# A change to a kernel

A Trainium2 kernel in raw Bass. Each change is traced through the code before it is run; then its result is given, and at the end why.

## The inputs

From the reference program:

~~~python
kernel_name = 'mk_vit_tower_postln_d4_tok_img768_r4_96759a'
~~~

The reference program's inputs, by name, type and shape:

~~~text
x: float32 [64, 64, 64, 3]
L0_tok_W: float32 [768, 192]
L0_tok_b: float32 [192]
L0_tok_pos_emb: float32 [16, 192]
L0_attn_w_attn: float32 [192, 576]
L0_attn_b_attn: float32 [576]
L0_attn_w_proj: float32 [192, 192]
L0_attn_b_proj: float32 [192]
L0_attn_rel_emb: float32 [511, 16]
L0_ffn_W1: float32 [768, 192]
L0_ffn_b1: float32 [768]
L0_ffn_W2: float32 [192, 768]
L0_ffn_b2: float32 [192]
L0_ffn_s_gelu: float32 []
L0_ffn_s_out: float32 []
L1_attn_qkv_weight: float32 [576, 192]
L1_attn_proj_weight: float32 [192, 192]
L1_ffn_qkv_w: float32 [192, 2304]
L1_ffn_qkv_b: float32 [2304]
L1_ffn_q_norm_w: float32 [64]
L1_ffn_q_norm_b: float32 [64]
L1_ffn_k_norm_w: float32 [64]
L1_ffn_k_norm_b: float32 [64]
L1_ffn_wg_w: float32 [192, 10]
L1_ffn_wg0_w: float32 [192, 2]
L1_ffn_wg1_w: float32 [192, 2]
L1_ffn_proj_w: float32 [768, 192]
L1_ffn_proj_b: float32 [192]
L2_attn_qkv_w: float32 [576, 192]
L2_attn_qkv_b: float32 [576]
L2_attn_grassman_scale: float32 []
L2_attn_conv_w: float32 [12, 24]
L2_attn_conv_b: float32 [12]
L2_attn_proj_w: float32 [192, 192]
L2_attn_proj_b: float32 [192]
L2_ffn_Wg: float32 [192, 8]
L2_ffn_bg: float32 [8]
L2_ffn_W1: float32 [8, 192, 768]
L2_ffn_b1: float32 [8, 768]
L2_ffn_W2: float32 [8, 768, 192]
L2_ffn_b2: float32 [8, 192]
L3_attn_sp_w: float32 [16, 192]
L3_attn_sp_b: float32 [16]
L3_attn_in_w: float32 [576, 192]
L3_attn_in_b: float32 [576]
L3_attn_out_w: float32 [192, 192]
L3_attn_out_b: float32 [192]
L3_attn_qw: float32 []
L3_ffn_router_w: float32 [192, 8]
L3_ffn_w_gate: float32 [8, 192, 192]
L3_ffn_w_up: float32 [8, 192, 192]
L3_ffn_w_down: float32 [8, 192, 192]
L3_ffn_ws_gate: float32 [192, 768]
L3_ffn_ws_up: float32 [192, 768]
L3_ffn_ws_down: float32 [768, 192]
L3_ffn_sg_w: float32 [192, 1]
L3_ffn_sg_b: float32 [1]
~~~

## The kernel

This version passes the check below. Parts that the changes do not touch are left out, as marked.

~~~python
import concourse.bass as bass
from concourse import mybir
from concourse.alu_op_type import AluOpType as ALU
from contextlib import ExitStack
import math
import numpy as np
FP32 = mybir.dt.float32
FP32R = mybir.dt.float32r
BF16 = mybir.dt.bfloat16
U32 = mybir.dt.uint32
ACT = mybir.ActivationFunctionType
AX = mybir.AxisListType
# ... lines 13 to 18 stand in the diff
PAIRS = TILES // 2
H = 12
HD = D // H
WD = 64
KC = D // 2
KR = D - P
KB = KC + 1
GROUP = 32
NG = P // GROUP
FF = 768
FC = FF // P
E = 8
LN_EPS = 1e-5
BANK = 512
MAGIC = 1.5 * 2.0 ** 23
class Steps:
    def __init__(self, eng, sem, per=0, index=None, before=0):
        self.eng, self.sem, self.per, self.index, self.n, self.before = eng, sem, per, index, 0, before
    def link(self, ins):
        self.n += 1
        ins.then_inc(self.sem, 1)
        self.eng.wait_ge(self.sem, (0 if self.index is None else self.index * self.per) + self.n + self.before)
    def end(self):
        assert self.index is None or self.n == self.per, (self.n, self.per)
def spread(ap, n):
    return ap.unsqueeze(ap.ndim).to_broadcast(list(ap.shape) + [n])
def spread_mid(ap, n):
    return ap.unsqueeze(1).to_broadcast([ap.shape[0], n, ap.shape[1]])
# ... lines 47 to 52 left out
    for _ in range(3):
# ... lines 54 to 56 left out
def at_least(eng, s, value):
    if not (isinstance(value, int) and value <= 0):
        eng.wait_ge(s, value)
# ... lines 60 to 71 left out
def vit_tower(nc, I, out, stop=99):
    ctx = ExitStack()
    with ctx:
        def sb(name, shape, dt=FP32):
            return ctx.enter_context(nc.sbuf_tensor(name, shape, dt))
        scratch = ExitStack()
        def local(name, shape, dt=FP32):
            return scratch.enter_context(nc.sbuf_tensor(name, shape, dt))
        of_phase = []
        def sem(name):
            of_phase.append(nc.alloc_semaphore(name))
            return of_phase[-1]
        def lasting(name):
            return ctx.enter_context(nc.semaphore(name))
# ... lines 86 to 90 left out
        PS = ctx.enter_context(nc.psum_tensor("PS", [P, 8, BANK], FP32))
        X = sb("X", [P, TILES, D])
        XT = sb("XT", [KB, 2, TOKENS])
        ones = sb("ones", [1, P])
# ... lines 95 to 104 left out
        S, PT = sb("S", [P, H, GROUP]), sb("PT", [P, H, GROUP])
# ... lines 106 to 115 left out
        GL, GA, GB = (sb(n, [P, TILES, 14]) for n in ("GL", "GA", "GB"))
        top8 = sb("top8", [P, TILES, 8])
        topi = sb("topi", [P, TILES, 8], U32)
        topf = sb("topf", [P, TILES, 8])
        G = sb("G", [P, TILES, H])
# ... lines 121 to 128 stand in the diff
        def pack(name, stack, parts):
            src = I[name]
            rows, cols = src.shape
            full = stack.enter_context(nc.sbuf_tensor("w_" + name, [KB if name in in_two else rows, cols], FP32))
            landed_at = lasting("in_" + name)
# ... lines 134 to 145 left out
        def load(eng, name):
            full, rows, landed_at = packs[name]
            eng.dma_start(full[0:rows, :], I[name]).then_inc(landed_at, 16)
        def bias_rows(eng, names):
            at = 0
            for name in names:
                full, rows, landed_at = packs[name]
# ... lines 153 to 161 stand in the diff
            ("l3_qkv", (2, 3 * D + HD)), ("l3_proj", (2, D)), ("l3_gates", (2, E + 1))))
        (moe_b2,) = pack("moe_b2", ctx, (("moe_b2", (D,)),))
        ctx.callback(early.close)
        l0_qkv, l0_proj = pack("l0", early, (("l0_qkv", (2, 3 * D)), ("l0_proj", (2, D))))
        (ff_w1,) = pack("ff_w1", early, (("ff_w1", (2, FF)),))
# ... lines 167 to 173 left out
        def landed(eng, *names):
            for n in names:
                s = loaded[n]
                eng.wait_ge(s, 32 if any(s is packs[m][2] for m in in_two) else 16)
        def keep_warm(pe, n, bank=7):
            for _ in range(n):
                pe.matmul(PS[:, bank, 0:(H + 2) * GROUP], identb[:], mask_block[:], start=True, stop=True, skip_group_check=True)
        def own(eng, s, value):
            if isinstance(value, int):
                at_least(eng, s, value)
                return
            eng.wait_ge(s, value)
            eng.sem_inc(order, 1)
# ... lines 187 to 233 left out
                def turn(m):
                    if m == 0:
                        landed(pe, "ident")
                    pe.wait_ge(emb_added, m + 1)
                    for t in range(2):
                        for c in range(2):
                            last = pe.transpose(PS[0:KC, 4 + m, c * 2 * P + t * P:c * 2 * P + (t + 1) * P],
                                                X[:, 2 * m + t, c * KC:(c + 1) * KC], ident[:])
                    last.then_inc(emb_turned, 1)
# ... lines 243 to 266 left out
        def norm_and_transpose(name, transpose=True, split=None, loads=()):
# ... lines 268 to 335 left out
        def attention(name, wqkv, wproj, w_names, mask, causal_rel=False, head_norm=False, quantum=False):
# ... lines 337 to 343 left out
            QKV, VB, SB, QVB, YB, TB, OB = range(7)
# ... lines 345 to 678 left out
        def wide_attention():
# ... lines 680 to 687 left out
            k = {n: sem("wide_" + n) for n in ("qk", "v", "vcopy", "sq", "var", "scaled", "turned", "affine", "score", "expin",
                                               "expd", "pt", "pv", "yn", "yt", "ytc", "proj", "added", "dve", "token_high",
                                               "token_low")}
            choice = Gates("heads", w_gates, "w_gates", 14, "heads")
            HB = H * WD // 2
            def pair(ap, m):
                return ap[:, :, m * 2 * P:(m + 1) * 2 * P]
            with nc.Block() as block:
                @block.sync
                def _(sp):
                    load(sp, "l2")
                @block.gpsimd
# ... lines 700 to 706 stand in the diff
                    choice.tensor(pe, 5)
# ... lines 708 to 714 stand in the diff
                        return last
                    def project(i):
                        if i < TILES:
                            pe.wait_ge(k["token_low"], i // 2 + 1)
# ... lines 719 to 743 left out
                    for i in range(TILES):
                        pe.wait_ge(k["affine"], i * 4 + 4)
                        pe.wait_ge(k["vcopy"], i + 1)
                        pe.matmul(PS[:, 6, 0:H * GROUP], identb[:], mask_block[:, 0:H * GROUP], start=True, stop=False,
                                  skip_group_check=True)
                        for h in range(H):
                            for g in range(NG):
                                r = slice(g * GROUP, (g + 1) * GROUP)
                                for d in range(2):
                                    last = pe.matmul(PS[r, 6, h * GROUP:(h + 1) * GROUP], KW[r, i % 2, 2 * h + d, :],
                                                     KW[r, i % 2, 2 * H + 2 * h + d, :], start=False, stop=True,
                                                     skip_group_check=True)
# ... lines 756 to 772 left out
                def _(act):
# ... lines 774 to 781 left out
                    def affine(i):
                        if i < TILES:
                            act.wait_ge(k["turned"], i + 1)
                            for j in range(2):
                                for d in range(2):
                                    v = KW[:, i % 2].rearrange("p (j h d) n -> p j h d n", j=2, d=2)[:, j, :, d, :]
                                    act.activation(v, v, ACT.Identity, scale=w_affine[:, 4 * j + d:4 * j + d + 1],
                                                   bias=w_affine[:, 4 * j + 2 + d:4 * j + 3 + d]).then_inc(k["affine"], 1)
                    def values_out(i):
                        if i < TILES:
                            act.wait_ge(k["v"], i + 1)
                            at_least(act, k["pv"], i)
                            act.activation(VW[:].rearrange("p (b n) -> p b n", b=2), PS[:, 6:8, 0:HB],
                                           ACT.Copy).then_inc(k["vcopy"], 1)
                    def output_out(i):
                        act.wait_ge(k["yt"], i + 1)
                        at_least(act, k["proj"], i)
# ... lines 799 to 805 stand in the diff
                    affine(0)
                    square(1)
# ... lines 808 to 817 left out
                def _(dve):
                    st = Steps(dve, k["dve"])
                    def variance(i):
                        if i < TILES:
                            for j in range(2):
                                dve.wait_ge(k["sq"], 2 * i + j + 1)
                                hs = slice(j * H, (j + 1) * H)
                                dve.tensor_reduce(wv[:, hs], SW[:, j * 2 * HB:(j + 1) * 2 * HB].rearrange("p (h d) -> p h d", d=WD),
                                                  AX.X, ALU.add).then_inc(k["var"], 1)
# ... lines 827 to 846 left out
                    for i in range(TILES):
# ... lines 848 to 864 left out
                        dve.tensor_tensor(YW[:].rearrange("p (b h d) -> p b h d", b=2, d=WD),
                                          PS[:, 4:6, 0:HB].rearrange("p b (h d) -> p b h d", d=WD),
                                          spread(wi[:, 0:H].rearrange("p (b h) -> p b h", b=2), WD), ALU.mult).then_inc(k["yn"], 1)
                    add_output(TILES - 1)
                    dve.wait_ge(k["added"], TILES)
        def grassmann_attention():
            k = {n: sem("gr_" + n) for n in ("qk", "qkc", "v", "vc", "a", "perm", "dve", "ss", "root", "squares", "soon", "done",
                                             "mixsum", "pad", "dt", "dtc", "mixed", "expin", "expd", "pt", "pv", "yn", "yt",
                                             "ytc", "proj", "added", "dve2")}
            NP = H // 2
            NM = 2 * NP
# ... lines 876 to 885 stand in the diff
            w = local("qr_w", [P, NM, M])
            tail, sums, sign, step, den, root = (local("qr_" + n, [P, NM]) for n in ("tail", "sums", "sign", "step", "den", "root"))
            DT = local("DT", [KB, 2, TOKENS])
# ... lines 889 to 892 left out
            def turn_heads(eng, t, half):
                n = IMAGES // TILES
                eng.wait_ge(k["qkc"], t + 1)
                eng.dma_start(rows_in[half * IMAGES + t * n:half * IMAGES + (t + 1) * n].rearrange("b n c d -> b n (c d)"),
                              tok[:, t, half * D:(half + 1) * D]).then_inc(k["a"], 16)
# ... lines 898 to 905 left out
            MB, TB, OB = 4, 5, 6
            YB = (7, 0)
            with nc.Block() as block:
# ... lines 909 to 971 left out
                def _(act):
# ... lines 973 to 987 left out
                    act.wait_ge(k["done"], 1)
# ... lines 989 to 991 left out
                    for q in (2, 3):
                        act.wait_ge(k["dt"], q + 1)
                        act.activation(tokens_of(q), turned_squares(q), ACT.Copy, scale=l2_scale[0:KC, 0:1]).then_inc(k["dtc"], 1)
# ... lines 995 to 998 left out
                    def output_out(i):
                        act.wait_ge(k["yt"], i + 1)
                        at_least(act, k["proj"], i)
                        act.activation(YT[0:KC, :, :], PS[0:KC, TB, 0:2 * P].rearrange("p (c n) -> p c n", c=2),
                                       ACT.Copy).then_inc(k["ytc"], 1)
# ... lines 1004 to 1006 left out
                        if i > 0:
                            output_out(i - 1)
# ... lines 1009 to 1014 stand in the diff
                    pool.memset(DT[KC:KB, :, :], 1.0).then_inc(k["pad"], 1)
                    pool.wait_ge(k["pad"], 1)
                @block.sync
                def _(sp):
                    for t in range(TILES):
                        turn_heads(sp, t, 0)
# ... lines 1021 to 1026 stand in the diff
                    st.link(dve.memset(R[:], 0.0))
                    for n in range(M):
                        dve.memset(R[:, :, n, n], 1.0).then_inc(k["dve"], 1)
                    st.n += M
# ... lines 1031 to 1048 left out
                        dve.tensor_tensor(sums[:], tail[:], cj[:, :, 0], ALU.add).then_inc(k["ss"], 1)
# ... lines 1050 to 1083 left out
                    dve.sem_inc(k["done"], 1)
# ... lines 1085 to 1230 left out
                    def add(m):
                        dve.wait_ge(k["yq"], m + 1)
                        xm = X[:, 2 * m:2 * m + 2, :]
                        dve.scalar_tensor_tensor(xm, fy[:, m, :].rearrange("p (t d) -> p t d", t=2), sc[:, 3:4], xm,
                                                 ALU.mult, ALU.add).then_inc(k["done"], 1)
# ... lines 1236 to 1319 left out
        HALF_TILES = TILES // 2
        def hidden_product(pe, bank, wh, wl, columns, half):
            n = slice(half * BANK, (half + 1) * BANK)
            pe.matmul(PS[:, bank, :], wh[:, 0, columns], XH[:, 0, n], start=True, stop=False)
            pe.matmul(PS[:, bank, :], wh[:, 0, columns], XL[:, n], start=False, stop=False)
            pe.matmul(PS[:, bank, :], wh[:, 1, columns], XH[:, 1, n], start=False, stop=False)
            pe.matmul(PS[:, bank, :], wl[:, 0, columns], XH[:, 0, n], start=False, stop=False)
            return pe.matmul(PS[:, bank, :], wl[:, 1, columns], XH[:, 1, n], start=False, stop=True)
# ... lines 1328 to 1330 left out
        def load_first(sp, e, j, base):
            w1 = base["names"][0]
            sp.dma_start(raw1[j][:].unsqueeze(1), I[w1].rearrange("e p n -> p e n")[:, bass.ds(e, 1)]).then_inc(in1[j], 16)
        def load_second(sp, e, j, base):
            w2, n = base["names"][1], base["second"]
            sp.dma_start(raw2[j][:, 0:n].unsqueeze(1), I[w2].rearrange("e p n -> p e n")[:, bass.ds(e, 1)]).then_inc(in2[j], 16)
        def leading_first(act, i, j, k, parts, base):
            wh1 = parts[j][0]
            own(act, in1[j], (i + 1) * 16 + base["in"])
            act.activation(wh1[:].rearrange("p c n -> p (c n)"), raw1[j][:], ACT.Copy).then_inc(k["high_w"], 1)
        def split_first(pool, base, k, parts):
            with pool.Fori(0, base["sets"] // 2) as i:
                for j in range(2):
                    wh1, wl1 = parts[j]
                    own(pool, k["high_w"], i * 2 + j + 1)
                    pool.tensor_tensor(wl1[:].rearrange("p c n -> p (c n)"), raw1[j][:],
# ... lines 1347 to 1485 stand in the diff
            PAIRED = glu["sets"]
            NT, NW = 3, 4
            parts = [(local(f"glu_wh1_{j}", [P, 2, FF], FP32R), local(f"glu_wl1_{j}", [P, 2, FF], FP32R)) for j in range(2)]
            w2 = [raw2[j][:, 0:NW * D].rearrange("p (c n) -> p c n", n=D) for j in range(2)]
            sg = local("glu_sg", [P, 2, BANK])
            hF = local("glu_hf", [P, 2, NT, BANK])
            steps = [(j, half) for j in range(2) for half in range(2)]
            NS = len(steps)
            chunks_of = [((0, 0), (2, 2)), ((1, 1), (2, 3))]
            BANKS, SUMS = 4, 8
            with nc.Block() as block:
                @block.sync
                def _(sp):
                    with sp.Fori(1, PAIRED // 2) as i:
                        for j in range(2):
                            sp.wait_ge(k["low_w"], i * 2 + j - 1)
                            load_first(sp, i * 2 + j, j, glu)
                            sp.wait_ge(k["y"], i * (NS * BANKS) + 2 * BANKS * j - 3)
# ... lines 1504 to 1508 left out
                def _(pe):
                    choice.tensor(pe, 7)
                    pe.sem_inc(k["y"], BANKS + 1)
                    def turn(i, last_turn):
                        def hidden(n):
                            j, half = steps[n % NS]
                            if half == 0:
                                own(pe, k["low_w"], i * 2 + n // 2 + 1)
                            for u in range(NT):
                                own(pe, k["hf"], i * (NS * NT) + n * NT + u + 1)
                                for which in range(2):
                                    last = hidden_product(pe, 2 * ((n * NT + u) % 2) + which, parts[j][0], parts[j][1],
                                                          slice((2 * u + which) * P, (2 * u + which + 1) * P), half)
                                last.then_inc(k["hid"], 1)
                        def second(n):
# ... lines 1524 to 1550 left out
                    def turn(i, last_turn):
                        for n, (j, half) in enumerate(steps):
                            for u in range(NT):
                                c = n * NT + u
                                act.wait_ge(k["hid"], i * (NS * NT) + c + 1)
                                act.activation(sg[:, c % 2, :], PS[:, 2 * (c % 2), :], ACT.Silu).then_inc(k["silu"], 1)
                            if half == 0 and not (last_turn and j == 1):
                                leading_first(act, i + j, 1 - j, k, parts, glu)
# ... lines 1559 to 1567 left out
                    dve.sem_inc(k["sum"], SUMS)
# ... lines 1569 to 1597 left out
                                dve.tensor_copy(GX[:].rearrange("p e t -> p t e"), G[:]).then_inc(k["gx"], 1)
# ... lines 1599 to 1606 left out
        def store():
            stored = sem("stored")
            with nc.Block() as block:
                @block.sync
                def _(sp):
                    sp.dma_start(out.rearrange("(t p) d -> p t d", p=P), X[:]).then_inc(stored, 16)
                    sp.wait_ge(stored, 16)
# ... lines 1614 to 1627 left out
        w_qkvh, w_qkvl = (early.enter_context(nc.sbuf_tensor(n, [KB, 2, 3 * H * WD], FP32R)) for n in ("w_qkvh", "w_qkvl"))
        attention("l1", l1_qkv, l1_proj, ("l1_qkv", "l1_proj"), mask_block, head_norm=True)
        end_phase()
        norm_and_transpose("n2", loads=("wide", "w_projb"))
# ... lines 1632 to 1660 stand in the diff
            return store()
        attention("l3", l3_qkv, l3_proj, ("l3_qkv", "l3_proj"), mask_block, quantum=True)
        end_phase()
        norm_and_transpose("n6", split=glu)
# ... lines 1665 to 1672 left out
def lay_out(a):
    f = np.float32
    def chunks(w, b=None):
        m = w.shape[1]
        r = np.zeros((KB, 2, m), f)
        r[:KC, 0], r[:KC, 1] = w[:KC], w[KC:]
        if b is not None:
            r[KC, 0] = b
        return r
    def rows(w):
        return np.ascontiguousarray(w.reshape(-1, P, w.shape[1]).transpose(1, 0, 2))
    def every(v):
        return np.ascontiguousarray(np.broadcast_to(np.reshape(v, (1, -1)), (P, np.size(v))))
# ... lines 1686 to 1694 left out
    off = -30000.0
    block = np.where(same, 0.0, off)
    causal = np.where(same & (j % SEQ <= n % SEQ), 0.0, off)
# ... lines 1698 to 1703 stand in the diff
    o["l0_proj"] = chunks(a["L0_attn_w_proj"], a["L0_attn_b_proj"])
    o["ff_w1"] = np.ascontiguousarray(a["L0_ffn_W1"].T.reshape(2, KC, FF).transpose(1, 0, 2))
    o["ff_b1"] = np.ascontiguousarray(a["L0_ffn_b1"].reshape(FC, P).T)
    o["ff_w2"] = rows(np.ascontiguousarray(a["L0_ffn_W2"].T))
# ... lines 1708 to 1722 left out
    def mixing(w, b):
# ... lines 1724 to 1726 left out
        return chunks(m.reshape(D, D), b)
    o["mix_a"] = mixing(a["L2_attn_conv_w"][:, :H], np.repeat(a["L2_attn_conv_b"], SEQ))
    o["mix_b"] = mixing(a["L2_attn_conv_w"][:, H:], None)
    o["moe_g"] = chunks(a["L2_ffn_Wg"], a["L2_ffn_bg"])
# ... lines 1731 to 1738 stand in the diff
    o["l3_proj"] = chunks(a["L3_attn_out_w"].T, a["L3_attn_out_b"])
    o["l3_qw"] = every(a["L3_attn_qw"])
    o["l3_gates"] = chunks(np.concatenate([a["L3_ffn_router_w"], a["L3_ffn_sg_w"]], 1),
                           np.concatenate([np.zeros(E, f), a["L3_ffn_sg_b"]]))
    gate = np.concatenate([a["L3_ffn_w_gate"], a["L3_ffn_ws_gate"].reshape(D, 4, D).transpose(1, 0, 2)])
    up = np.concatenate([a["L3_ffn_w_up"], a["L3_ffn_ws_up"].reshape(D, 4, D).transpose(1, 0, 2)])
    down = np.concatenate([a["L3_ffn_w_down"], a["L3_ffn_ws_down"].reshape(4, D, D)])
# ... lines 1746 to 1752 left out
    def packed(*names):
        return np.concatenate([o[n].reshape(o[n].shape[0], -1) for n in names], 1)
    weights = {"l0": ("l0_qkv", "l0_proj"), "l1": ("l1_qkv", "l1_proj", "w_gates"), "w_qkv": ("w_qkv",),
               "l2": ("l2_qkv", "l2_proj", "mix_a", "mix_b", "moe_g"), "l3": ("l3_qkv", "l3_proj", "l3_gates")}
    r = {n: packed(*parts) for n, parts in weights.items()}
# ... lines 1758 to 1764 stand in the diff
    for n in ("tok_w", "ff_w1", "moe_b2", "w_projb"):
        r[n] = packed(n)
    for n in ("patches", "moe_w1", "moe_w2", "gu", "down"):
# ... lines 1768 to 1782 left out
~~~

## The check

Each version is built for the chip and then run in the instruction-level simulator with its race detector on. The run must end, and the outputs must be finite and agree with the reference within bounds. A version can fail by a data race, a semaphore race, a deadlock, NaN or inf, wrong values, a read of memory that it has not written, or a refusal by the build. The simulator fills memory that was never written with NaN and refuses most reads of bytes that still belong to an earlier tile.

## Change 1, to the kernel above

~~~diff
--- before.py
+++ after.py
@@ -13,6 +13,7 @@
 D = 192
 SEQ = 16
 IMAGES = 64
+SLOTS = 23
 TOKENS = IMAGES * SEQ
 P = 128
 TILES = TOKENS // P
@@ -121,8 +122,11 @@
         gm, gs_ = sb("gm", [P, TILES, 1]), sb("gs", [P, TILES, 1])
         GT = sb("GT", [E, TOKENS])
         GX = sb("GX", [P, H, TILES])
-        XH = sb("XH", [P, 2, TOKENS], FP32R)
-        XL = sb("XL", [P, TOKENS], FP32R)
+        zero = sb("zero", [P, D])
+        earlierb, onesb = sb("earlierb", [P, P], BF16), sb("onesb", [P, P], BF16)
+        rows_there = nc.dram_tensor("rows_there", (SLOTS * P, D), FP32).ap()
+        results_there = nc.dram_tensor("results_there", (SLOTS * P, D), FP32).ap()
+        zeroed, cleared = lasting("zeroed"), lasting("cleared")
         loaded, packs = {}, {}
         in_two = ("l0", "l1", "w_qkv", "l2", "l3")
         early = ExitStack()
@@ -153,9 +157,9 @@
                 n = full.shape[1]
                 eng.dma_start(full[KC:KB, :], I["bias_rows"][:, at:at + n]).then_inc(landed_at, 16)
                 at += n
-        ident, iota10, block01, half01, l2_scale, l3_qw, rel, moe_b1 = pack("lasting", ctx, (
+        ident, iota10, block01, half01, l2_scale, l3_qw, rel, earlier, slot_tile = pack("lasting", ctx, (
             ("ident", (P,)), ("iota10", (10,)), ("block01", (GROUP,)), ("half01", (2,)), ("l2_scale", (3,)),
-            ("l3_qw", (1,)), ("rel", (HD,)), ("moe_b1", (E, FC))))
+            ("l3_qw", (1,)), ("rel", (HD,)), ("earlier", (P,)), ("slot_tile", (SLOTS,))))
         l2_qkv, l2_proj, mix_a, mix_b, moe_g = pack("l2", ctx, (
             ("l2_qkv", (2, 3 * D)), ("l2_proj", (2, D)), ("mix_a", (2, D)), ("mix_b", (2, D)), ("moe_g", (2, E))))
         l3_qkv, l3_proj, l3_gates = pack("l3", ctx, (
@@ -700,7 +704,7 @@
                 def _(pool):
                     for m in range(PAIRS):
                         pool.wait_ge(k["token_high"], m + 1)
-                        pool.tensor_tensor(pair(x_low, m), pair(XT, m), pair(XH[0:KB], m), ALU.subtract).then_inc(k["token_low"], 1)
+                        pool.tensor_tensor(pair(x_low, m), pair(XT, m), pair(x_high[0:KB], m), ALU.subtract).then_inc(k["token_low"], 1)
                         pool.wait_ge(k["token_low"], m + 1)
                 @block.tensor
                 def _(pe):
@@ -708,7 +712,7 @@
                     landed(pe, "w_proj", "w_projb")
                     def product(bank, i, block):
                         ts = slice(i * P, (i + 1) * P)
-                        terms = [(c, u, v) for c in range(2) for u, v in ((XH, w_qkvh), (x_low, w_qkvh), (XH, w_qkvl))]
+                        terms = [(c, u, v) for c in range(2) for u, v in ((x_high, w_qkvh), (x_low, w_qkvh), (x_high, w_qkvl))]
                         for m, (c, u, v) in enumerate(terms):
                             last = pe.matmul(PS[:, bank, 0:HB], u[0:KB, c, ts], v[:, c, block * HB:(block + 1) * HB],
                                              start=(m == 0), stop=(m == len(terms) - 1))
@@ -799,7 +803,7 @@
                         act.activation(YTW[:].rearrange("p (b j) n -> p b (j n)", b=2), PS[:, 4:6, 0:3 * P],
                                        ACT.Copy).then_inc(k["ytc"], 1)
                     for m in range(PAIRS):
-                        act.activation(pair(XH[0:KB], m), pair(XT, m), ACT.Copy).then_inc(k["token_high"], 1)
+                        act.activation(pair(x_high[0:KB], m), pair(XT, m), ACT.Copy).then_inc(k["token_high"], 1)
                     choice.scalar(act)
                     square(0)
                     values_out(0)
@@ -876,10 +880,10 @@
             M = SEQ
             VA = local("VA", [P, TILES, D])
             tok = local("qr_tok", [P, TILES, 2 * D])
+            TV = tok[:].rearrange("p t c -> p (t c)").rearrange("p (c a b) -> p c a b", c=NM, a=M)
             rows_in = local("qr_in", [P, M, NM, M])
+            T = rows_in[:].rearrange("p n c d -> p (n c d)")
             A = local("qr_a", [P, NM, M, M])
-            TV = local("qr_tv", [P, NM, M, M])
-            T = local("qr_t", [P, NM * M * M])
             R = local("qr_dots", [P, NP, M, M])
             R2 = local("qr_squares", [P, M, NP, M])
             col = local("qr_col", [P, NM, M])
@@ -1009,6 +1013,10 @@
                     output_out(TILES - 1)
                 @block.gpsimd
                 def _(pool):
+                    pool.memset(zero[:], 0.0).then_inc(zeroed, 1)
+                    landed(pool, "earlier")
+                    pool.tensor_copy(earlierb[:], earlier[:]).then_inc(zeroed, 1)
+                    pool.memset(onesb[:], 1.0).then_inc(zeroed, 1)
                     landed(pool, "mix_a", "mix_b")
                     pool.tensor_tensor(mix_a[:], mix_a[:], mix_b[:], ALU.add).then_inc(k["mixsum"], 1)
                     pool.wait_ge(k["mixsum"], 1)
@@ -1021,6 +1029,14 @@
                     load(sp, "l3")
                     load(sp, "moe_b2")
                     sp.wait_ge(k["a"], 2 * TILES * 16)
+                    sp.wait_ge(zeroed, 1)
+                    sp.dma_start(rows_there.rearrange("(j p) d -> p j d", p=P),
+                                 zero[:].unsqueeze(1).to_broadcast([P, SLOTS, D])).then_inc(cleared, 16)
+                    for e in range(E):
+                        at_least(sp, k["ss"], 2 * e)
+                        sp.dma_start(W1[:, e].rearrange("p c n -> p (c n)"), I["moe_w1"][e]).then_inc(in_w1, 16)
+                        sp.wait_ge(k["ss"], 2 * e + 1)
+                        sp.dma_start(W2[:, e].rearrange("p c n -> p (c n)"), I["moe_w2"][e]).then_inc(in_w2, 16)
                 @block.vector
                 def _(dve):
                     st = Steps(dve, k["dve"])
@@ -1347,139 +1363,217 @@
                                        wh1[:].rearrange("p c n -> p (c n)"), ALU.subtract).then_inc(k["low_w"], 1)
                     own(pool, k["low_w"], i * 2 + j + 1)
         def gelu_experts():
-            k = {n: sem("moe_" + n) for n in ("high_w", "low_w", "hid", "gelu", "y", "sum", "gx", "gt", "gtc", "bias", "biased")}
+            k = {n: sem("moe_" + n) for n in ("chosen", "rank", "slots", "tiles", "dve", "gx", "gt", "gtc", "bias", "biased", "sum",
+                                              "rows_turned", "rows_copied", "hid", "gelu", "hid_turned", "hid_copied", "y",
+                                              "y_copied", "stored")}
+            sent = [sem(f"moe_sent_{i}") for i in range(2 * TILES)]
+            fetched = [sem(f"moe_fetched_{i}") for i in range(2 * TILES)]
+            groups = (0, 1, 2, 4, 8, 13, 18, SLOTS)
+            in_rows = [sem(f"moe_rows_{g}") for g in range(len(groups) - 1)]
             choice = Gates("moe_g", moe_g, "moe_g", E, "moe")
-            parts = [(local(f"moe_wh1_{j}", [P, 2, FF], FP32R), local(f"moe_wl1_{j}", [P, 2, FF], FP32R)) for j in range(2)]
-            hF = local("moe_hf", [P, 2, FC, BANK])
-            w2 = [raw2[j][:, 0:moe["second"]].rearrange("p (c n) -> p c n", n=D) for j in range(2)]
-            steps = [(j, half) for j in range(2) for half in range(2)]
-            NS = len(steps)
+            one = local("moe_one", [P, 2, TILES, E])
+            both = local("moe_both", [P, TILES + 1, E], BF16)
+            step, below = local("moe_step", [P, E]), local("moe_below", [P, E, E])
+            over, weighed = local("moe_over", [P, E, E]), local("moe_weighed", [P, E, E])
+            tiles, base, end = (local("moe_" + n, [P, E]) for n in ("tiles", "base", "end"))
+            place = local("moe_place", [P, TILES, E])
+            mine, slotf = local("moe_mine", [P, 2, TILES * E]), local("moe_slotf", [P, 2 * TILES])
+            slots = local("moe_slots", [P, 2 * TILES], U32)
+            done, expertf = local("moe_done", [P, SLOTS, E]), local("moe_expertf", [P, SLOTS])
+            expert = local("moe_expert", [P, SLOTS], U32)
+            rows = local("moe_rows", [P, SLOTS, D])
+            turned = local("moe_turned", [KB, 2, 2, P])
+            hidden = local("moe_hidden", [P, 2, FF])
+            hidden_turned = local("moe_hidden_turned", [P, 2, FC, P])
+            results = local("moe_results", [P, SLOTS, D])
+            back = local("moe_back", [P, 2 * TILES, D])
+            RB, TB, YB = 6, 4, 7
+            HALF = FF // 2
             with nc.Block() as block:
                 @block.sync
                 def _(sp):
-                    with sp.Fori(1, E // 2) as i:
-                        for j in range(2):
-                            sp.wait_ge(k["low_w"], i * 2 + j - 1)
-                            load_first(sp, i * 2 + j, j, moe)
-                            sp.wait_ge(k["y"], i * NS + 2 * j + 1)
-                            load_second(sp, i * 2 + j, j, moe)
+                    for i in range(2 * TILES):
+                        sp.wait_ge(sent[i], 16)
+                    for g in range(len(groups) - 1):
+                        a, b = groups[g], groups[g + 1]
+                        sp.dma_start(rows[:, a:b], rows_there[a * P:b * P].rearrange("(j p) d -> p j d", p=P)).then_inc(in_rows[g], 16)
+                    for j in range(SLOTS):
+                        sp.wait_ge(k["y_copied"], j + 1)
+                        sp.dma_start(results_there[j * P:(j + 1) * P], results[:, j]).then_inc(k["stored"], 16)
                 @block.gpsimd
                 def _(pool):
-                    split_first(pool, moe, k, parts)
+                    pool.wait_ge(cleared, 16)
+                    pool.wait_ge(k["slots"], 1)
+                    for i in range(2 * TILES):
+                        pool.indirect_dma_start(rows_there, bass.IndirectOffsetOnAxis(ap=slots[:, i:i + 1], axis=0),
+                                                X[:, i % TILES, :], None).then_inc(sent[i], 16)
+                    pool.wait_ge(k["stored"], SLOTS * 16)
+                    for i in range(2 * TILES):
+                        pool.indirect_dma_start(back[:, i, :], None, results_there,
+                                                bass.IndirectOffsetOnAxis(ap=slots[:, i:i + 1], axis=0)).then_inc(fetched[i], 16)
                 @block.tensor
                 def _(pe):
                     choice.tensor(pe, 7)
+                    pe.wait_ge(zeroed, 3)
+                    pe.wait_ge(k["chosen"], 1)
+                    counts = PS[:, RB, 0:(TILES + 1) * E]
+                    pe.matmul(counts, earlierb[:], both[:].rearrange("p t e -> p (t e)"), start=True, stop=False, skip_group_check=True)
+                    for t in range(TILES):
+                        last = pe.matmul(PS[:, RB, (t + 1) * E:(TILES + 1) * E].rearrange("p (t e) -> p t e", e=E), onesb[:],
+                                         spread_mid(both[:, t, :], TILES - t), start=False, stop=(t == TILES - 1),
+                                         skip_group_check=True)
+                    last.then_inc(k["rank"], 1)
                     landed(pe, "ident", "moe_b2")
-                    pe.sem_inc(k["y"], 3)
-                    def turn(i, first, last_turn):
-                        def hidden(n):
-                            j, half = steps[n % NS]
-                            if half == 0:
-                                own(pe, k["low_w"], i * 2 + n // 2 + 1)
-                            for f in range(FC):
-                                own(pe, k["gelu"], i * (NS * FC) + n * FC + f + 1)
-                                hidden_product(pe, (n * FC + f) % 4, parts[j][0], parts[j][1],
-                                               slice(f * P, (f + 1) * P), half).then_inc(k["hid"], 1)
-                        def second(n):
-                            j, half = steps[n]
-                            if half == 0:
-                                own(pe, in2[j], (i + 1) * 16 + moe["in"])
-                            own(pe, k["gelu"], i * (NS * FC) + (n + 1) * FC + 4)
-                            own(pe, k["sum"], i * (NS * HALF_TILES) + (n + 1) * HALF_TILES)
-                            for t in range(HALF_TILES):
-                                for f in range(FC):
-                                    last = pe.matmul(PS[:, 4 + 2 * half + t // 2, (t % 2) * D:(t % 2 + 1) * D],
-                                                     hF[:, half, f, t * P:(t + 1) * P], w2[j][:, f, :],
-                                                     start=(f == 0), stop=(f == FC - 1))
-                            last.then_inc(k["y"], 1)
-                        def turn_gates():
-                            pe.wait_ge(k["gx"], 1)
-                            for t in range(TILES):
-                                last = pe.transpose(PS[0:E, 6 + t // 4, (t % 4) * P:(t % 4 + 1) * P], G[:, t, 0:E], ident[:])
-                            last.then_inc(k["gt"], 1)
-                        def bias():
-                            pe.wait_ge(k["gtc"], 2)
-                            pe.wait_ge(k["gelu"], E * 2 * FC + 4)
-                            for t in range(TILES):
-                                last = pe.matmul(PS[:, t // 2, (t % 2) * D:(t % 2 + 1) * D], GT[:, t * P:(t + 1) * P], moe_b2[:],
-                                                 start=True, stop=True)
-                            last.then_inc(k["bias"], 1)
-                        if first:
-                            hidden(0)
-                        for n in range(NS):
-                            if n + 1 < NS or not last_turn:
-                                hidden(n + 1)
-                            if first and n == 1:
-                                pe.wait_ge(k["gtc"], 2)
-                            if last_turn and n == NS - 1:
-                                bias()
-                            second(n)
-                            if first and n == 0:
-                                turn_gates()
-                    turn(0, True, False)
-                    with pe.Fori(1, E // 2 - 1) as i:
-                        turn(i, False, False)
-                    turn(E // 2 - 1, False, True)
+                    pe.wait_ge(k["gx"], 1)
+                    for t in range(TILES):
+                        last = pe.transpose(PS[0:E, t // 4, (t % 4) * P:(t % 4 + 1) * P], G[:, t, 0:E], ident[:])
+                    last.then_inc(k["gt"], 1)
+                    pe.wait_ge(k["tiles"], 1)
+                    of_tile = [pe.value_load(expert[0:1, j:j + 1], min_val=0, max_val=E - 1) for j in range(SLOTS)]
+                    pe.wait_ge(in_w1, E * 16)
+                    pe.wait_ge(in_w2, E * 16)
+                    pe.wait_ge(k["gtc"], 2)
+                    for i in (10, 15):
+                        pe.wait_ge(sent[i], 16)
+                        keep_warm(pe, 12, 5)
+                    def turn_rows(j):
+                        if j >= SLOTS:
+                            return
+                        if j in groups:
+                            pe.wait_ge(in_rows[groups.index(j)], 16)
+                        at_least(pe, k["rows_copied"], j)
+                        for c in range(2):
+                            last = pe.transpose(PS[0:KC, TB, c * P:(c + 1) * P],
+                                                rows[:, j, c * KC:(c + 1) * KC], ident[:])
+                        last.then_inc(k["rows_turned"], 1)
+                    def first_layer(j):
+                        if j >= SLOTS:
+                            return
+                        pe.wait_ge(k["rows_copied"], j + 1)
+                        at_least(pe, k["gelu"], 2 * (j - 1))
+                        for b in range(2):
+                            for c in range(2):
+                                last = pe.matmul(PS[:, 2 * (j % 2) + b, 0:HALF], turned[:, j % 2, c, :],
+                                                 W1[:, bass.ds(of_tile[j], 1), c, b * HALF:(b + 1) * HALF],
+                                                 start=(c == 0), stop=(c == 1))
+                            last.then_inc(k["hid"], 1)
+                    def turn_hidden(j):
+                        pe.wait_ge(k["gelu"], 2 * j + 2)
+                        at_least(pe, k["hid_copied"], 2 * j)
+                        for f in range(FC):
+                            last = pe.transpose(PS[:, 5 + f // 3, (f % 3) * P:(f % 3 + 1) * P], hidden[:, j % 2, f * P:(f + 1) * P],
+                                                ident[:])
+                            if f % 3 == 2:
+                                last.then_inc(k["hid_turned"], 1)
+                    def second_layer(j):
+                        if j < 0:
+                            return
+                        pe.wait_ge(k["hid_copied"], 2 * j + 2)
+                        at_least(pe, k["y_copied"], j)
+                        for f in range(FC):
+                            last = pe.matmul(PS[:, YB, 0:D], hidden_turned[:, j % 2, f, :],
+                                             W2[:, bass.ds(of_tile[j], 1), f, :], start=(f == 0), stop=(f == FC - 1))
+                        last.then_inc(k["y"], 1)
+                    turn_rows(0)
+                    turn_rows(1)
+                    first_layer(0)
+                    for j in range(SLOTS):
+                        first_layer(j + 1)
+                        turn_rows(j + 2)
+                        second_layer(j - 1)
+                        turn_hidden(j)
+                    second_layer(SLOTS - 1)
+                    for t in range(TILES):
+                        last = pe.matmul(PS[:, t // 2, (t % 2) * D:(t % 2 + 1) * D], GT[:, t * P:(t + 1) * P], moe_b2[:],
+                                         start=True, stop=True)
+                    last.then_inc(k["bias"], 1)
                 @block.scalar
                 def _(act):
-                    landed(act, "moe_b1")
-                    act.sem_inc(k["gelu"], 4)
-                    def turn(i, first, last_turn):
-                        for n, (j, half) in enumerate(steps):
-                            own(act, k["y"], i * NS + n + 2)
-                            for f in range(FC):
-                                own(act, k["hid"], i * (NS * FC) + n * FC + f + 1)
-                                act.activation(hF[:, half, f, :], PS[:, (n * FC + f) % 4, :], ACT.Gelu,
-                                               bias=moe_b1[:, bass.ds(i * 2 + j, 1), f]).then_inc(k["gelu"], 1)
-                            if half == 0 and not (last_turn and j == 1):
-                                leading_first(act, i + j, 1 - j, k, parts, moe)
-                            if first and n == 1:
-                                act.wait_ge(k["gt"], 1)
-                                for b in range(2):
-                                    act.activation(GT[:, b * BANK:(b + 1) * BANK], PS[0:E, 6 + b, :], ACT.Copy).then_inc(k["gtc"], 1)
-                    leading_first(act, 0, 0, k, parts, moe)
                     choice.scalar(act)
-                    turn(0, True, False)
-                    with act.Fori(1, E // 2 - 1) as i:
-                        turn(i, False, False)
-                    turn(E // 2 - 1, False, True)
+                    act.wait_ge(k["gt"], 1)
+                    for b in range(2):
+                        act.activation(GT[:, b * BANK:(b + 1) * BANK], PS[0:E, b, :], ACT.Copy).then_inc(k["gtc"], 1)
+                    def gelu(j):
+                        if j >= SLOTS:
+                            return
+                        at_least(act, k["hid_turned"], 2 * (j - 1))
+                        for b in range(2):
+                            act.wait_ge(k["hid"], 2 * j + b + 1)
+                            act.activation(hidden[:, j % 2, b * HALF:(b + 1) * HALF], PS[:, 2 * (j % 2) + b, 0:HALF],
+                                           ACT.Gelu).then_inc(k["gelu"], 1)
+                    def result(j):
+                        if j < 0:
+                            return
+                        act.wait_ge(k["y"], j + 1)
+                        act.activation(results[:, j], PS[:, YB, 0:D], ACT.Copy).then_inc(k["y_copied"], 1)
+                    gelu(0)
+                    for j in range(SLOTS):
+                        gelu(j + 1)
+                        result(j - 1)
+                    result(SLOTS - 1)
                 @block.vector
                 def _(dve):
+                    st = Steps(dve, k["dve"])
+                    landed(dve, "iota10", "slot_tile")
+                    dve.memset(turned[KC:KB], 1.0).then_inc(k["dve"], 1)
+                    dve.memset(both[:, TILES, :], 0.0).then_inc(k["dve"], 1)
+                    dve.tensor_scalar(step[:], iota10[:, 0:E], float(P), None, ALU.mult).then_inc(k["dve"], 1)
+                    dve.tensor_tensor(below[:], spread(iota10[:, 0:E], E), spread_mid(iota10[:, 0:E], E), ALU.is_gt).then_inc(k["dve"], 1)
+                    st.n += 4
                     choice.first(dve, 7)
-                    dve.sem_inc(k["sum"], 2 * HALF_TILES)
-                    def turn(i, first, last_turn):
-                        def add(n):
-                            j, half = steps[n]
-                            dve.wait_ge(k["y"], i * NS + n + 4)
-                            own(dve, k["sum"], i * (NS * HALF_TILES) + (n + 2) * HALF_TILES)
-                            for t in range(HALF_TILES):
-                                xt = X[:, half * HALF_TILES + t, :]
-                                dve.scalar_tensor_tensor(xt, PS[:, 4 + 2 * half + t // 2, (t % 2) * D:(t % 2 + 1) * D],
-                                                         GX[:, bass.ds(i * 2 + j, 1), half * HALF_TILES + t], xt, ALU.mult,
-                                                         ALU.add).then_inc(k["sum"], 1)
-                        def add_bias():
-                            dve.wait_ge(k["bias"], 1)
-                            dve.wait_ge(k["sum"], (E * 2 + 1) * HALF_TILES)
-                            for m in range(PAIRS):
-                                xm = X[:, 2 * m:2 * m + 2, :]
-                                dve.tensor_tensor(xm, PS[:, m, 0:2 * D].rearrange("p (t d) -> p t d", t=2), xm,
-                                                  ALU.add).then_inc(k["biased"], 1)
-                            dve.wait_ge(k["biased"], PAIRS)
-                        if first:
-                            choice.third(dve)
-                            dve.tensor_copy(GX[:, 0:E, :].rearrange("p e t -> p t e"), G[:, :, 0:E]).then_inc(k["gx"], 1)
-                            dve.wait_ge(k["gx"], 1)
-                        for n in range(1, NS):
-                            add(n - 1)
-                        if last_turn:
-                            add_bias()
-                        add(NS - 1)
                     choice.second(dve)
-                    turn(0, True, False)
-                    with dve.Fori(1, E // 2 - 1) as i:
-                        turn(i, False, False)
-                    turn(E // 2 - 1, False, True)
-                    dve.wait_ge(k["sum"], (E * 2 + 2) * HALF_TILES)
+                    for i in range(2):
+                        dve.tensor_tensor(one[:, i], spread_mid(iota10[:, 0:E], TILES), spread(topf[:, :, i], E),
+                                          ALU.is_equal).then_inc(k["dve"], 1)
+                    st.n += 2
+                    dve.wait_ge(k["dve"], st.n)
+                    dve.tensor_tensor(both[:, 0:TILES, :], one[:, 0], one[:, 1], ALU.add).then_inc(k["chosen"], 1)
+                    dve.wait_ge(k["rank"], 1)
+                    counts = PS[:, RB, 0:(TILES + 1) * E].rearrange("p (t e) -> p t e", e=E)
+                    st.link(dve.tensor_tensor(over[:], spread(counts[:, TILES, :], E), spread_mid(step[:], E), ALU.is_gt))
+                    st.link(dve.tensor_reduce(tiles[:], over[:], AX.X, ALU.add))
+                    st.link(dve.tensor_tensor(weighed[:], spread_mid(tiles[:], E), below[:], ALU.mult))
+                    st.link(dve.tensor_reduce(base[:], weighed[:], AX.X, ALU.add))
+                    st.link(dve.scalar_tensor_tensor(place[:], spread_mid(base[:], TILES), float(P), counts[:, 0:TILES, :],
+                                                     ALU.mult, ALU.add))
+                    st.link(dve.tensor_tensor(mine[:], one[:].rearrange("p i t e -> p i (t e)"),
+                                              spread_mid(place[:].rearrange("p t e -> p (t e)"), 2), ALU.mult))
+                    st.link(dve.tensor_reduce(slotf[:], mine[:].rearrange("p i (t e) -> p (i t) e", e=E), AX.X, ALU.add))
+                    dve.tensor_copy(slots[:], slotf[:]).then_inc(k["slots"], 1)
+                    st.link(dve.tensor_tensor(end[:], base[:], tiles[:], ALU.add))
+                    st.link(dve.tensor_tensor(done[:], spread_mid(end[:], SLOTS), spread(slot_tile[:], E), ALU.is_le))
+                    st.link(dve.tensor_reduce(expertf[:], done[:], AX.X, ALU.add))
+                    dve.tensor_scalar(expert[:], expertf[:], float(E - 1), None, ALU.min).then_inc(k["tiles"], 1)
+                    choice.third(dve)
+                    dve.sem_inc(k["gx"], 1)
+                    def rows_copied(j):
+                        if j < SLOTS:
+                            dve.wait_ge(k["rows_turned"], j + 1)
+                            dve.tensor_copy(turned[0:KC, j % 2], PS[0:KC, TB, 0:2 * P].rearrange(
+                                "p (c n) -> p c n", c=2)).then_inc(k["rows_copied"], 1)
+                    rows_copied(0)
+                    rows_copied(1)
+                    for j in range(SLOTS):
+                        rows_copied(j + 2)
+                        at_least(dve, k["y"], j - 1)
+                        for b in range(2):
+                            dve.wait_ge(k["hid_turned"], 2 * j + b + 1)
+                            dve.tensor_copy(hidden_turned[:, j % 2, 3 * b:3 * b + 3, :],
+                                            PS[:, 5 + b, 0:3 * P].rearrange("p (f n) -> p f n", f=3)).then_inc(k["hid_copied"], 1)
+                    for i in range(2 * TILES):
+                        dve.wait_ge(sent[i], 16)
+                    dve.wait_ge(k["bias"], 1)
+                    for m in range(PAIRS):
+                        xm = X[:, 2 * m:2 * m + 2, :]
+                        dve.tensor_tensor(xm, PS[:, m, 0:2 * D].rearrange("p (t d) -> p t d", t=2), xm, ALU.add).then_inc(k["biased"], 1)
+                    dve.wait_ge(k["biased"], PAIRS)
+                    for i in range(2 * TILES):
+                        dve.wait_ge(fetched[i], 16)
+                        at_least(dve, k["sum"], i - TILES + 1)
+                        xt = X[:, i % TILES, :]
+                        dve.scalar_tensor_tensor(xt, back[:, i, :], top8[:, i % TILES, i // TILES:i // TILES + 1], xt,
+                                                 ALU.mult, ALU.add).then_inc(k["sum"], 1)
+                    dve.wait_ge(k["sum"], 2 * TILES)
         def silu_experts():
             k = {n: sem("glu_" + n) for n in ("high_w", "low_w", "hid", "silu", "hf", "y", "sum", "gx")}
             choice = Gates("glu_g", l3_gates, "l3_gates", E + 1, "shared")
@@ -1632,29 +1726,34 @@
         end_phase()
         if stop == 3:
             return store()
-        x_low = early.enter_context(nc.sbuf_tensor("x_low", [KB, 2, TOKENS], FP32R))
+        x_high, x_low = (early.enter_context(nc.sbuf_tensor(n, [KB, 2, TOKENS], FP32R)) for n in ("x_high", "x_low"))
         wide_attention()
         end_phase()
         early.close()
-        raw1 = [sb(f"raw1_{j}", [P, 2 * FF]) for j in range(2)]
-        raw2 = [sb(f"raw2_{j}", [P, FC * D]) for j in range(2)]
-        in1, in2 = ([lasting(f"in_raw{n}_{j}") for j in range(2)] for n in (1, 2))
-        moe = dict(names=("moe_w1", "moe_w2"), sets=E, second=FC * D)
-        moe["in"] = 0
-        glu = dict(names=("gu", "down"), sets=H // 2, second=4 * D)
-        glu["in"] = moe["sets"] // 2 * 16
+        middle = ExitStack()
+        ctx.callback(middle.close)
+        W1 = middle.enter_context(nc.sbuf_tensor("moe_w1", [KB, E, 2, FF], FP32))
+        W2 = middle.enter_context(nc.sbuf_tensor("moe_w2", [P, E, FC, D], FP32))
+        in_w1, in_w2 = lasting("in_moe_w1"), lasting("in_moe_w2")
         norm_and_transpose("n3")
         end_phase()
         if stop == 4:
             return store()
         grassmann_attention()
         end_phase()
-        norm_and_transpose("n4", split=moe)
+        norm_and_transpose("n4")
         end_phase()
         if stop == 5:
             return store()
         gelu_experts()
         end_phase()
+        middle.close()
+        raw1 = [sb(f"raw1_{j}", [P, 2 * FF]) for j in range(2)]
+        raw2 = [sb(f"raw2_{j}", [P, FC * D]) for j in range(2)]
+        in1, in2 = ([lasting(f"in_raw{n}_{j}") for j in range(2)] for n in (1, 2))
+        glu = {"names": ("gu", "down"), "sets": H // 2, "second": 4 * D, "in": 0}
+        XH = sb("XH", [P, 2, TOKENS], FP32R)
+        XL = sb("XL", [P, TOKENS], FP32R)
         norm_and_transpose("n5")
         end_phase()
         if stop == 6:
@@ -1698,6 +1797,8 @@
     o["keys_causal"] = causal.astype(f)
     o["keys_block"] = block.astype(f)
     o["block01"] = same.astype(f)
+    o["earlier"] = np.triu(np.ones((P, P), f), 1)
+    o["slot_tile"] = every(np.arange(SLOTS, dtype=f))
     o["half01"] = np.concatenate([(n % GROUP < SEQ), (n % GROUP >= SEQ)], 1).astype(f)
     o["rel"] = np.tile(np.concatenate([np.zeros((1, HD), f), a["L0_attn_rel_emb"][:SEQ - 1]]), (P // SEQ, 1))
     o["l0_qkv"] = chunks(a["L0_attn_w_attn"], a["L0_attn_b_attn"])
@@ -1731,8 +1832,7 @@
     o["moe_b2"] = a["L2_ffn_b2"]
     def first_weights(w):
         return np.concatenate([w[:P], np.concatenate([w[P:], w[P:]])], 1)
-    o["moe_w1"] = np.stack([first_weights(a["L2_ffn_W1"][e]) for e in range(E)])
-    o["moe_b1"] = a["L2_ffn_b1"].reshape(E, FC, P).transpose(2, 0, 1)
+    o["moe_w1"] = np.stack([chunks(a["L2_ffn_W1"][e], a["L2_ffn_b1"][e]).reshape(KB, 2 * FF) for e in range(E)])
     o["moe_w2"] = np.stack([rows(a["L2_ffn_W2"][e]).reshape(P, FC * D) for e in range(E)])
     o["l3_qkv"] = chunks(np.concatenate([a["L3_attn_in_w"].T[:, :2 * D], a["L3_attn_sp_w"].T, a["L3_attn_in_w"].T[:, 2 * D:]], 1),
                          np.concatenate([a["L3_attn_in_b"][:2 * D], a["L3_attn_sp_b"], a["L3_attn_in_b"][2 * D:]]))
@@ -1758,7 +1858,7 @@
     r["bias_rows"] = np.concatenate([w[KC:KB] for w in r.values()], 1)
     for n in weights:
         r[n] = r[n][0:KC]
-    r["lasting"] = packed("ident", "iota10", "block01", "half01", "l2_scale", "l3_qw", "rel", "moe_b1")
+    r["lasting"] = packed("ident", "iota10", "block01", "half01", "l2_scale", "l3_qw", "rel", "earlier", "slot_tile")
     r["front"] = packed("pos", "tok_b", "keys_causal", "keys_block")
     r["ff"] = packed("ff_w2", "ff_b1", "ff_b2", "ff_s")
     r["wide"] = packed("w_proj", "w_affine")
~~~

### Trace

1. Hunks in order.
 - `SLOTS = 23`.
 - `XH`, `XL` leave the early set. `zero`, `earlierb`, `onesb`, DRAM `rows_there`/`results_there`, and semaphores `zeroed`, `cleared` arrive.
 - The "lasting" pack swaps `moe_b1` for `earlier`, `slot_tile`.
 - `wide_attention` uses `x_high` for `XH`.
 - Grassmann: `TV` aliases `tok`, `T` aliases `rows_in`. Pool gains three writes; SP gains the clear and 16 weight loads.
 - `gelu_experts` is rewritten with top-2 routing and banks 0-7.
 - Driver: `x_high`, stack `middle` with `W1`, `W2`; `raw1`, `raw2`, `XH`, `XL` come later; `glu["in"] = 0`.
 - Host: `earlier`, `slot_tile`, and `moe_w1` with its bias row.

2. Are 23 slots enough? There are 1024 tokens x 2 = 2048 rows. The sum of ceil(n/128) over 8 experts is at most (2048 + 8*127)/128 = 23.9, so 23. `over` compares the count with 0, 128, ..., 896; a count of 1024 gives 8 tiles. Enough.

3. Is the rank right? `earlier = triu(ones, 1)`, so row k feeds column m for k < m: an exclusive prefix inside a tile. `onesb` then adds tile t to columns (t+1)*8 to 72, of size (8-t)*8, matching `spread_mid(..., TILES - t)`. Column block 8 starts at 0 from the memset `both[:, TILES, :]` and ends as the total. Only the first matmul has `start=True`, over all 72 columns of bank 6. By the Trainium skill's PSUM page later ones then add. Values 0/1 are exact in bf16.

4. Slot arithmetic. `below[e,e'] = e > e'`, so `base` is the exclusive sum of tiles. `place = base*128 + rank`. `slotf` has index i*8 + t, read as `slots[:, i:i+1]` with `X[:, i % TILES, :]`. Expert of slot j is the number of ends <= j, clipped to 7. With tiles (3,2,...), ends are 3,5,...: slot 2 gives 0, slot 3 gives 1. Each dependent DVE step goes through `st.link`. The first four increments and two `one` writes are covered by `wait_ge(k["dve"], 6)`. No index is repeated in a scatter.

5. Can `sp.wait_ge(zeroed, 1)` be met by the wrong increment? Pool issues memset of `zero`, the copy, then the memset of `onesb`. The first increment is the `zero` memset on one in-order queue; PE waits for all 3. The DMA clear ends at `cleared` 16, on which Pool waits before scattering.

6. The aliases. `tok` is 8*384 = 3072 floats, `TV` 12*16*16 = 3072; `rows_in` 16*12*16 = 3072, `T` likewise. Whether the first writes of `T` and `TV` follow the last reads of `rows_in` and `tok` lies in lines left out; the printed lines show no conflict. The sequence copies `tok` to `rows_in` and works in `A` after that.

7. Weight loads in Grassmann: SP waits for `ss` up to 15. `ss` rises in a column step of a 16-column factorisation; the loop head is left out. The loads write `W1`, `W2` after `early.close()`, behind `end_phase`. PE waits `in_w1` and `in_w2` for 8*16 = 128, the full total of each.

8. DRAM traffic. Scatter i increments `sent[i]`; SP waits for all 16 before reading `rows_there` by groups 0,1,2,4,8,13,18. Unfilled rows are zeros from the clear. Results: 23 stores, Pool waits `stored` 368, the full total, before gathering. DVE waits for every `sent[i]` before writing `X`, and for `fetched[i]` before `back[:, i]`. In the last loop i = 8 needs `sum` 1, which covers tile 0's first addition.

9. PE `turn_rows` and `turned`. Turn 0 waits for group 0; turn 1 waits `rows_copied` 1. The copy of row tile j+2 overwrites `turned[j%2]`, read by `first_layer(j)`. `turn_rows(j+2)` is issued after `first_layer(j+1)`, and matmuls complete in program order by the skill's TensorE page, so `rows_turned` j+3 implies that `first_layer(j)` has ended. Row 96 holds 1.0 from the memset; `chunks` puts the bias in row 96 of chunk 0 and zero in chunk 1, so the bias enters once.

10. Banks.
 - `first_layer(j)` uses 2*(j%2)+b after `gelu` 2(j-1), the readers of j-2. For j = 10 that is 18 = two per tile for 0..8.
 - `turn_hidden(j)` uses 5 and 6 after `hid_copied` 2j. Bank 6 earlier held counts, read before `tiles`, which PE awaited.
 - `keep_warm` in bank 5 precedes on the same engine.
 - Bank 7 waits `y_copied` j; bank 4 waits `rows_copied` j.
 - Gates transpose into banks 0 and 1; `gtc` 2 precedes the hidden matmuls.
 - Bias writes banks 0-3 after `second_layer(22)`, which waited `hid_copied` 46, behind `gelu` 46.

11. SBUF reuse. `gelu(j)` waits `hid_turned` 2(j-1), so `hidden[j%2]` was transposed for j-2. The hidden-turned copy at j waits `y` j-1, so `second_layer(j-2)` is done. No early overwrite.

12. Deadlock by hand.
 - j = 0: PE `first_layer(1)` needs `rows_copied` 2, given before DVE's loop. `turn_rows(2)` lets DVE proceed; `turn_hidden(0)` needs `gelu` 2 from `gelu(0)`.
 - j = 10: `second_layer(9)` needs `hid_copied` 20 (DVE trip 9) and `y_copied` 9 (Act trip 9, `result(8)`, after `gelu(10)`, whose matmul was issued in PE trip 9). `turn_hidden(10)` needs `gelu` 22, also Act trip 9.
 - j = 22: `first_layer(23)` and `turn_rows(24)` return; the final `second_layer(22)` needs `y_copied` 22 from Act trip 22.
 No cycle.

13. `dve.sem_inc(k["gx"], 1)` is a sequencer act. Is `G` complete? The removed code read `G` in a DVE copy directly after `choice.third`. The skill's Vector page says that needs a wait, so `third` appears to end with one; its body is left out, as is that of `second`, which writes `topf`. Whether `top8` carries the final gate weights is also in lines left out.

14. Legality. DVE's memset starts at partition 96. Pool touches no PSUM. The W1 operand has shape [97, 1, 384] against an output [128, 384]: element counts agree. 23 `value_load` results stay live on PE; the Trainium skill does not say how many registers there are.

15. Space. `W1` 49152 + `W2` 36864 = 86016 B; gelu locals about 65300 B; visible lasting buffers about 43000 B. The visible part is near 194 KB of about 212,800 B, with some buffers left out. No overflow is shown.

16. `XH` and `XL` are first written in the `split=glu` norm, after their late allocation. `glu["in"] = 0` matches fresh `in1`, `in2` that the MoE no longer uses.

17. Weighing: no printed line yields a certain fault. The riskiest new access is DVE's overwrite of `turned[j%2]`, closed by `turn_rows(j + 2)` being issued after `first_layer(j + 1)`. Left open are the aliases, `top8`, registers and space. The forecast is a pass.

Verdict before the run: it passes the check (chance of passing: 67 in 100).

### Result

The version passed the check. It also gave the right result on a Trainium2 chip.

## Why change 1 passed

A near version failed with a data race:

~~~text
PsumBankConflict: PSUM bank conflict (core 0): DVE READ(PS) and the earlier PE WRITE(PS) both use PSUM bank 4, partitions 0-31, and nothing orders them: the earlier instruction is PE instruction #4301 and engine DVE is only synchronized with PE instructions through #4299.
Prior Instruction I-8499 :  PE Matmult out=[dt.float32@PS_set+2432:[[4096, 96], [1, 128]]] in=[dt.float32@w_lasting_set:[[343, 128], [1, 128]], dt.float32@moe_rows_set+288:[[4416, 128], [1, 96]]] start_tensor_calc=True stop_tensor_calc=True is_transpose=True tile_size=(128, 128) tile_position=(0, 0)  update:S[moe_rows_turned]++1
[cut]
~~~

From that version to this one:

~~~diff
--- before.py
+++ after.py
@@ -1442,7 +1442,7 @@
                         if j in groups:
                             pe.wait_ge(in_rows[groups.index(j)], 16)
-                        at_least(pe, k["rows_copied"], j - 1)
+                        at_least(pe, k["rows_copied"], j)
                         for c in range(2):
-                            last = pe.transpose(PS[0:KC, TB, (2 * (j % 2) + c) * P:(2 * (j % 2) + c + 1) * P],
+                            last = pe.transpose(PS[0:KC, TB, c * P:(c + 1) * P],
                                                 rows[:, j, c * KC:(c + 1) * KC], ident[:])
                         last.then_inc(k["rows_turned"], 1)
@@ -1470,7 +1470,7 @@
                             return
                         pe.wait_ge(k["hid_copied"], 2 * j + 2)
-                        at_least(pe, k["y_copied"], j - 1)
+                        at_least(pe, k["y_copied"], j)
                         for f in range(FC):
-                            last = pe.matmul(PS[:, YB, (j % 2) * D:(j % 2 + 1) * D], hidden_turned[:, j % 2, f, :],
+                            last = pe.matmul(PS[:, YB, 0:D], hidden_turned[:, j % 2, f, :],
                                              W2[:, bass.ds(of_tile[j], 1), f, :], start=(f == 0), stop=(f == FC - 1))
                         last.then_inc(k["y"], 1)
@@ -1506,5 +1506,5 @@
                             return
                         act.wait_ge(k["y"], j + 1)
-                        act.activation(results[:, j], PS[:, YB, (j % 2) * D:(j % 2 + 1) * D], ACT.Copy).then_inc(k["y_copied"], 1)
+                        act.activation(results[:, j], PS[:, YB, 0:D], ACT.Copy).then_inc(k["y_copied"], 1)
                     gelu(0)
                     for j in range(SLOTS):
@@ -1550,5 +1550,5 @@
                         if j < SLOTS:
                             dve.wait_ge(k["rows_turned"], j + 1)
-                            dve.tensor_copy(turned[0:KC, j % 2], PS[0:KC, TB, 2 * (j % 2) * P:(2 * (j % 2) + 2) * P].rearrange(
+                            dve.tensor_copy(turned[0:KC, j % 2], PS[0:KC, TB, 0:2 * P].rearrange(
                                 "p (c n) -> p c n", c=2)).then_inc(k["rows_copied"], 1)
                     rows_copied(0)
~~~

The easiest place to break is a PSUM bank written by PE and read by another engine. `turn_rows(j)` writes bank 4 only after `at_least(pe, k["rows_copied"], j)`, so DVE has finished copying every row tile before j. `second_layer(j)` likewise waits for `y_copied` j before writing bank 7.

The near version put two row tiles in halves of bank 4 and waited for `rows_copied` j - 1. Turn 1 then waited for 0, which is no wait, so it could write while DVE copied turn 0. The message fits: output offset 2432 is 2048 + 384, column block 3 of bank 4, and input offset 288 is 192 + 96, row tile 1, chunk 1. PE #4301 is that transpose. DVE is synchronized only through #4299, likely the last transpose of turn 0, and the DVE read is likely the copy of turn 0.

Disjoint columns do not help: the PSUM skill page makes bank and 32-partition quadrant the unit of collision, and the message applies a bank rule too. Bank 7 had the same pattern, with Act as the reader. The message does not name it, and no run shows it alone.

The other direction is kept by `dve.wait_ge(k["rows_turned"], j + 1)` and `act.wait_ge(k["y"], j + 1)`.

The trace in hindsight. Step 10 decided it, in "Bank 7 waits `y_copied` j; bank 4 waits `rows_copied` j", though step 17 ranked the `turned` overwrite as riskier. One slip: step 1 says "`XH`, `XL` leave the early set"; they were made by `sb(...)` on `ctx`, not on the `early` stack. The other counts hold when redone: 23 slots, 72 columns, 368, 46, 86016 bytes, and locals of 65320 bytes. Step 6 (order of work in `A`), step 13 (the end of `choice.third`) and the lasting buffers of step 15 rested on left-out lines or a guess. The pass and the chip's right result settle the open doubts on the aliases, `top8`, PE registers and space for the inputs run.

To carry over. When a pipelined loop reuses a PSUM bank between PE and a reading engine, check that the writer waits for the reader's latest copy out of that bank, not merely of its own columns, since halves of one bank in the same quadrant still collide.
